# A change to a kernel

A Trainium2 kernel in raw Bass. Each change is traced through the code before it is run; then its result is given, and at the end why.

## The inputs

The reference program's inputs, by name, type and shape:

~~~text
x: float32 [6250, 256]
src: int32 [100000]
dst: int32 [100000]
edge_attr_64: float32 [100000, 64]
L0_gnn_eps: float32 []
L0_gnn_ee_w1: float32 [64, 256]
L0_gnn_ee_b1: float32 [256]
L0_gnn_ee_w2: float32 [256, 256]
L0_gnn_ee_b2: float32 [256]
L0_gnn_w1: float32 [256, 1024]
L0_gnn_b1: float32 [1024]
L0_gnn_g1: float32 [1024]
L0_gnn_be1: float32 [1024]
L0_gnn_w2: float32 [1024, 1024]
L0_gnn_b2: float32 [1024]
L0_gnn_g2: float32 [1024]
L0_gnn_be2: float32 [1024]
L0_gnn_w3: float32 [1024, 256]
L0_gnn_b3: float32 [256]
L0_gnn_bn_g: float32 [256]
L0_gnn_bn_b: float32 [256]
L1_gnn_W: float32 [256, 256]
L1_gnn_b: float32 [256]
L1_gnn_a_src: float32 [1, 8, 32]
L1_gnn_a_trg: float32 [1, 8, 32]
~~~

## The kernel

This version passes the check below. Parts that the changes do not touch are left out, as marked.

~~~python
from contextlib import ExitStack
import concourse.bass as bass
from concourse import mybir
F32, F16, I32, I16 = mybir.dt.float32, mybir.dt.float16, mybir.dt.int32, mybir.dt.int16
BF16 = mybir.dt.bfloat16
ALU = mybir.AluOpType
ACT = mybir.ActivationFunctionType
AX = mybir.AxisListType.X
PE, DVE = mybir.EngineType.PE, mybir.EngineType.DVE
P = 128
N, D, E, ED, H = 6250, 256, 100000, 64, 1024
TN = 125
NT = N // TN
CB = 4
BE = CB * P
RING = 4
NB = -(-E // (BE * RING)) * RING
NBP = NB + RING
NCH = NBP * CB
KH, KD = H // P, D // P
HEADS, HD = 8, 32
TW = D + HEADS
AW = D + 2 * HEADS
LN_EPS = 1e-5
SLOPE = 0.2
GUARD = 1e-10
WS = 64.0
PG = 5
WROWS = KD + KH + KH * D // H
FAR = -1.0e30
CAP = 87.0
def build(nc, t, out):
    with ExitStack() as ctx:
        keep = Memory(nc, ctx)
        dram = {
            "tab0": nc.dram_tensor("tab0_scratch", (N, 2 * D), F16, kind="Internal").ap(),
            "tab1": nc.dram_tensor("tab1_scratch", (N, TW), F32, kind="Internal").ap(),
            "x1": nc.dram_tensor("x1_scratch", (N, D), F32, kind="Internal").ap(),
            "sched": nc.dram_tensor("sched_scratch", (2, NBP + 4), I32, kind="Internal").ap(),
            "spans": nc.dram_tensor("spans_scratch", (NBP + 4, 2), I32, kind="Internal").ap(),
        }
        sb = {"cols_in": keep.sem("cols_in")}
        for name, shape, dt in [
            ("acc", [P, NT, 2 * D], F32),
            ("ident", [P, P], F32), ("iota16", [P, TN], F16),
            ("negbase", [P, NT], F32), ("nodeid", [P, NT], F32),
            ("st", [P, NT, 2 * HEADS], F32),
            ("lneps", [P, 1], F32), ("rstd0", [P, NT], F32), ("nmr0", [P, NT], F32),
            ("srcs", [P, NCH], I32),
        ]:
            sb[name] = keep.sb(name, shape, dt)
        with ExitStack() as first:
            layer0 = Memory(nc, first)
            for name, shape, dt in [
                ("w", [P, WROWS, 2, H], F16),
            ]:
                sb[name] = layer0.sb(name, shape, dt)
            with ExitStack() as edge_mlp:
                for name, shape, dt in [("ewa", [P, D], F16), ("ewb", [ED + 2, D], F16), ("dsts", [P, NCH + CB], F32)]:
                    sb[name] = Memory(nc, edge_mlp).sb(name, shape, dt)
                stale = prepare(nc, t, dram, sb)
                edges0(nc, t, dram, sb)
            nodes(nc, t, dram, sb, stale)
        maxima, selfmax, ctrg, x1_tail = edges1(nc, t, dram, sb, keep)
        finish(nc, t, dram, sb, maxima, selfmax, ctrg, x1_tail, out)
class Memory:
    def __init__(self, nc, ctx):
        self.nc, self.ctx, self.sems = nc, ctx, []
    def sb(self, name, shape, dt):
        return self.ctx.enter_context(self.nc.sbuf_tensor(name, shape, dt))
    def ps(self, name, shape, dt=F32):
        return self.ctx.enter_context(self.nc.psum_tensor(name, shape, dt))
    def sem(self, name):
        self.sems.append(self.ctx.enter_context(self.nc.semaphore(name)))
        return self.sems[-1]
def prepare(nc, t, dram, sb):
    with ExitStack() as ctx:
        m = Memory(nc, ctx)
        acc, rstd, nmr = sb["acc"], sb["rstd0"], sb["nmr0"]
        CH = NT // PG
        HALF = 112
        icol = m.sb("icol", [P, P], I32)
        idiag = m.sb("idiag", [P, P], I32)
        ineg = m.sb("ineg", [P, NT], I32)
        inode = m.sb("inode", [P, NT], I32)
        ithr = m.sb("ithr", [P, NT - 1], I32)
        thr = m.sb("thr", [P, NT - 1], F32)
        b2bc = m.sb("p_b2bc", [TN, D], F32)
        eps1 = m.sb("eps1", [P, 1], F32)
        er = m.sb("er", [P, D], F32)
        ebr = m.sb("ebr", [ED + 2, D], F32)
# ... lines 92 to 98 stand in the diff
        ext = m.sb("ext", [half, 4], F32)
        cmp_ = m.sb("cmp_", [half, 4, NT - 1], F32)
        tile = m.sb("tile", [half, 4], F32)
        sched_sb = m.sb("sched_sb", [half, 2, 2], I32)
        spans_sb = m.sb("spans_sb", [half, 2, 2], I32)
# ... lines 104 to 110 stand in the diff
        tb_ready, t_free = m.sem("tb_ready"), m.sem("t_free")
        tb_stored = [m.sem(f"tb_stored{s}") for s in range(2)]
        dve_chain = m.sem("p_dve_chain")
        sched_ready, stored = m.sem("sched_ready"), m.sem("p_stored")
        x_v = t["x"].rearrange("(t p) c -> p t c", p=TN)
        tb_v = dram["tab0"].rearrange("(t p) c -> p t c", p=TN)
        splits = (slice(0, HALF), slice(HALF, TN))
        def tiles(c):
            return slice(c * PG, (c + 1) * PG)
        block = ctx.enter_context(nc.Block())
        @block.sync
        def _(sp):
            sp.dma_start(drow[:], t["dst_flat"].rearrange("(p j e) -> p j e", p=half, j=2)).then_inc(ld_dst, 16)
            for c in range(CH):
                for rows in splits:
                    sp.dma_start(acc[rows, tiles(c), 0:D], x_v[rows, tiles(c), :]).then_inc(ld_x[c], 16)
            sp.dma_start(sb["srcs"][:], t["src_cols"]).then_inc(stored, 16)
            sp.wait_ge(sched_ready, 1)
            sp.sem_inc(sched_ready, -1)
            sp.dma_start(dram["spans"][1:NBP + 1].rearrange("(p j) c -> p (j c)", j=2), spans_sb[:].rearrange("p j c -> p (j c)")).then_inc(stored, 16)
            sp.dma_start(dram["spans"][0:1], spans_sb[0:1, 0, :]).then_inc(stored, 16)
            for p in range(2):
                line = dram["sched"][p]
                sp.dma_start(line[1:NBP + 1].rearrange("(p j) -> p j", j=2), sched_sb[:, p, :]).then_inc(stored, 16)
                sp.dma_start(line[0:1].unsqueeze(0), sched_sb[0:1, p, 0:1]).then_inc(stored, 16)
            for c in range(CH):
                sp.wait_ge(tb_ready, c + 1)
                for rows in splits:
                    sp.dma_start(tb_v[rows, tiles(c), :], tb[rows, c % 2]).then_inc(tb_stored[c % 2], 16)
            sp.wait_ge(stored, 112)
            for s in range(2):
                sp.wait_ge(tb_stored[s], 32 * (CH // 2))
        @block.gpsimd
        def _(pool):
            pool.iota(icol[:], [[1, P]], base=0, channel_multiplier=0).then_inc(iotas, 1)
            pool.iota(idiag[:], [[1, P]], base=0, channel_multiplier=-1).then_inc(iotas, 1)
            pool.iota(ineg[:], [[-TN, NT]], base=0, channel_multiplier=0).then_inc(iotas, 1)
            pool.iota(inode[:], [[TN, NT]], base=0, channel_multiplier=1).then_inc(iotas, 1)
# ... lines 149 to 162 stand in the diff
            act.dma_start(er[0:ED, :], t["L0_gnn_ee_w1"]).then_inc(ld_small, 16)
            act.dma_start(er[ED:2 * ED, :], t["L0_gnn_ee_w1"]).then_inc(ld_small, 16)
            act.dma_start(ebr[0:ED, :], t["L0_gnn_ee_w1"]).then_inc(ld_small, 16)
            act.dma_start(ebr[ED:ED + 2, :], t["L0_gnn_ee_b1"].partition_broadcast(2)).then_inc(ld_small, 16)
            act.dma_start(eps1[:], t["L0_gnn_eps"].partition_broadcast(P)).then_inc(ld_small, 16)
            def deviation(c):
                act.wait_ge(var_ready, c + 1)
                act.activation(rstd[0:TN, tiles(c)], mv[:, tiles(c), 1], ACT.Sqrt, bias=sb["lneps"][0:TN, :]).then_inc(sd_ready, 1)
            def normalised(c):
                act.wait_ge(coef_ready, c + 1)
                for k in range(c * PG, (c + 1) * PG):
                    h = acc[0:TN, k, 0:D]
                    ins = act.activation(h, h, ACT.Relu, bias=nmr[0:TN, k:k + 1], scale=rstd[0:TN, k:k + 1])
                ins.then_inc(norm_ready, 1)
            def high(c):
                act.wait_ge(t_ready, c + 1)
                if c >= 2:
                    act.wait_ge(tb_stored[c % 2], 32 * (c // 2))
                act.activation(tb[:, c % 2, :, 0:D], ht[:, c % 2], ACT.Copy).then_inc(hi_ready, 1)
            act.wait_ge(consts, 1)
            act.activation(acc[:, NT // 2:NT, D:2 * D], sb["lneps"][:].unsqueeze(2).broadcast_to([P, NT - NT // 2, D]), ACT.Copy, scale=0.0)
            for c in range(CH + 2):
                if c >= 2:
                    high(c - 2)
                if c < CH:
                    deviation(c)
                    normalised(c)
            act.wait_ge(eb_split, 1)
            act.sem_inc(eb_split, -1)
            act.dma_start(sb["ewb"][ED:ED + 1, :], ebh[ED:ED + 1, :]).then_inc(ewb_done, 16)
            act.wait_ge(ewb_done, 16)
        @block.vector
        def _(dve):
            def settled(ins):
                ins.then_inc(dve_chain, 1)
                dve.wait_ge(dve_chain, 1)
                dve.sem_inc(dve_chain, -1)
            settled(dve.memset(sb["lneps"][:], LN_EPS))
            dve.sem_inc(consts, 1)
            dve.wait_ge(iotas, 5)
            settled(dve.tensor_copy(sb["iota16"][:], icol[:, 0:TN]))
# ... lines 204 to 210 stand in the diff
                    ins = dve.bn_stats(stat[:, k, :], acc[0:TN, k, 0:D])
                settled(ins)
                for k in range(c * PG, (c + 1) * PG):
                    ins = dve.bn_aggr(mv[:, k, :], stat[:, k, :])
                ins.then_inc(var_ready, 1)
            def coefficients(c):
                dve.wait_ge(sd_ready, c + 1)
                settled(dve.reciprocal(rstd[0:TN, tiles(c)], rstd[0:TN, tiles(c)]))
                dve.scalar_tensor_tensor(out=nmr[0:TN, tiles(c)], in0=mv[:, tiles(c), 0], scalar=-1.0, in1=rstd[0:TN, tiles(c)],
                                         op0=ALU.mult, op1=ALU.mult).then_inc(coef_ready, 1)
            def own(c):
                h = acc[0:TN, tiles(c), 0:D]
                dve.wait_ge(t_ready, c + 1)
                settled(dve.scalar_tensor_tensor(out=h, in0=h, scalar=eps1[0:TN, :], in1=ht[:, c % 2], op0=ALU.mult, op1=ALU.add))
            def low(c):
                dve.wait_ge(hi_ready, c + 1)
                settled(dve.tensor_tensor(tb[:, c % 2, :, D:2 * D], ht[:, c % 2], tb[:, c % 2, :, 0:D], ALU.subtract))
                dve.sem_inc(tb_ready, 1)
                dve.sem_inc(t_free, 1)
            dve.wait_ge(ld_dst, 16)
            for j in range(2):
                settled(dve.tensor_reduce(ext[:, j:j + 1], drow[:, j, :], AX, ALU.min))
                settled(dve.tensor_reduce(ext[:, 2 + j:3 + j], drow[:, j, :], AX, ALU.max))
            dve.wait_ge(ld_small, 16 * 6)
            settled(dve.tensor_scalar(eps1[:], eps1[:], 1.0, None, ALU.add))
            settled(dve.tensor_copy(sb["ewa"][:], er[:]))
            settled(dve.tensor_copy(ebh[:], ebr[:]))
            settled(dve.tensor_tensor(sb["ewb"][:], ebr[:], ebh[:], ALU.subtract))
            dve.sem_inc(eb_split, 1)
            stats(0)
            coefficients(0)
            settled(dve.tensor_tensor(cmp_[:], ext[:].unsqueeze(2).broadcast_to([half, 4, NT - 1]),
                                      thr[0:half, :].unsqueeze(1).broadcast_to([half, 4, NT - 1]), ALU.is_ge))
            settled(dve.tensor_reduce(tile[:], cmp_[:], AX, ALU.add))
            settled(dve.tensor_copy(sched_sb[:, 0, :], tile[:, 0:2]))
            settled(dve.tensor_scalar(sched_sb[:, 1, :], tile[:, 2:4], 1.0, None, ALU.add))
            dve.tensor_copy(spans_sb[:], sched_sb[:].rearrange("p c j -> p j c")).then_inc(sched_ready, 1)
            for c in range(CH + 2):
                if c >= 2:
                    low(c - 2)
                if 1 <= c < CH:
                    own(c - 1)
                if c + 1 < CH:
                    stats(c + 1)
                    coefficients(c + 1)
            own(CH - 1)
    return range(m.sems[0].num, m.sems[-1].num + 1)
def one_hot16(dve, out, iota_ps, dsts, negbase, b, tile):
    at = dsts[:, bass.ds(CB * (b + 1), CB)].unsqueeze(2).broadcast_to([P, CB, TN])
    return dve.scalar_tensor_tensor(out=out, in0=at, scalar=negbase[:, bass.ds(tile, 1)],
                                    in1=iota_ps.unsqueeze(1).broadcast_to([P, CB, TN]),
                                    op0=ALU.add, op1=ALU.is_equal)
def tiles_of(nc, engine, table, b, n):
    why = "the schedule counts the tile bounds that a dst has passed: 0 to NT - 1, and one more for ends"
    both = []
    for part, least in ((0, 0), (1, 1)):
        _, v = nc.values_load_multi_w_load_instructions(
            table[0:1, part, bass.ds(b + 1, n)], engines=[engine], min_val=least, max_val=NT - 1 + part,
            skip_runtime_bounds_check_because=why)
        both.append(v)
    return list(zip(*both))
def edges0(nc, t, dram, sb):
    with ExitStack() as ctx:
        m = Memory(nc, ctx)
        acc, iota16, negbase, ewa, ewb = sb["acc"], sb["iota16"], sb["negbase"], sb["ewa"], sb["ewb"]
        srcs = sb["srcs"]
        dsts = sb["dsts"]
        DEEP = 6
        FULL, REST = divmod(NB, DEEP)
        table = sb["st"][0:1].rearrange("p t c -> p (t c)")[:, 0:2 * (NBP + 4)].bitcast(I32).rearrange("p (c n) -> p c n", c=2)
        rows = m.sb("rows", [P, DEEP, CB, 2 * D], F16)
        ea = m.sb("ea", [P, 2, BE], F32)
        eab = m.sb("eab", [P, 2, BE], F16)
        eah = m.sb("eah", [ED + 2, 2, BE], F16)
        rh = m.sb("rh", [P, 2, CB, D], F16)
        rl = m.sb("rl", [P, 2, CB, D], F16)
        hot = m.sb("hot", [P, 3, CB, TN], F16)
        w = sb["w"]
        centred = m.sb("centred", [P, H], F32)
        wsum = m.sb("wsum", [P, 1], F32)
        wneg = m.sb("wneg", [P, 1], F32)
        wmean = m.sb("wmean", [P, WROWS], F32)
        TURNS = (NB // RING - 1) // WROWS
        assert 1 + WROWS * TURNS == NB // RING
        mlp_ps = m.ps("mlp_ps", [P, 2, CB, D])
        sum_ps = m.ps("sum_ps", [TN, 3, 2 * D])
        iota_ps = m.ps("e_iota_ps", [P, TN])[:]
        ld_tab = m.sem("ld_tab")
        rows_ready = [m.sem(f"rows_ready{s}") for s in range(DEEP)]
        ea_ready = [m.sem(f"ea_ready{s}") for s in range(2)]
        ea_free = m.sem("ea_free")
        ones_ready = m.sem("ones_ready")
        ea_high = m.sem("ea_high")
        ea_split = m.sem("ea_split")
        mlp_done = m.sem("mlp_done")
        r_high = m.sem("r_high")
        r_split = m.sem("r_split")
        r_free = m.sem("r_free")
        rows_free = m.sem("rows_free")
        x_chain = m.sem("x_chain")
        hot_ready = m.sem("hot_ready")
        sum_done = m.sem("sum_done")
        xhot_ready = m.sem("xhot_ready")
        xsum_done = m.sem("xsum_done")
        chain_sem = m.sem("e_chain")
        w_loaded, w_taken = m.sem("w_loaded"), m.sem("w_taken")
        wneg_ready, w_centred, w_high, w_split = m.sem("wneg_ready"), m.sem("w_centred"), m.sem("w_high"), m.sem("w_split")
        w_chain = m.sem("w_chain")
        def whole(r):
            return w[:, bass.ds(r, 1)].rearrange("p a q n -> p (a q n)").bitcast(F32)
        def half(r, q):
            return w[:, bass.ds(r, 1), q, :].rearrange("p a n -> p (a n)")
        lines = m.sem("e_lines")
        block = ctx.enter_context(nc.Block())
        @block.sync
        def _(sp):
            sp.dma_start(table[:, :, 0:NBP + 1], dram["sched"][:, 0:NBP + 1].unsqueeze(0)).then_inc(ld_tab, 16)
            def load(b, s):
                eb = t["edge_t"][bass.ds(b, 1)].rearrange("a d e -> (a d) e")
                sp.dma_start(ea[0:ED, s, :], eb).then_inc(ea_ready[s], 16)
                sp.dma_start(ea[ED:P, s, :], eb).then_inc(ea_ready[s], 16)
            def turn(i):
                for u in range(RING):
                    sp.wait_ge(ea_free, 1)
                    sp.sem_inc(ea_free, -1)
                    load(RING * i + u + 1, (u + 1) % 2)
            def load_row(r):
                sp.dma_start(whole(r), t["w_rows"][bass.ds(r, 1)].rearrange("a p n -> (a p) n")).then_inc(w_loaded, 16)
            load(0, 0)
            sp.sem_inc(ea_free, 1)
            load_row(0)
            turn(0)
            with sp.Fori(0, WROWS - 1) as r:
                with sp.Fori(0, TURNS // 2) as k:
                    turn(TURNS * r + k + 1)
                sp.wait_ge(w_taken, 1)
                sp.sem_inc(w_taken, -1)
                load_row(r + 1)
                with sp.Fori(TURNS // 2, TURNS) as k:
                    turn(TURNS * r + k + 1)
            with sp.Fori(NB // RING - TURNS, NB // RING) as i:
                turn(i)
        @block.gpsimd
        def _(pool):
            pool.memset(eah[ED:ED + 2, :, :], 1.0).then_inc(ones_ready, 1)
            for b in range(NB):
                if b >= DEEP:
                    pool.wait_ge(rows_free, b - DEEP + 1)
                for k in range(CB):
                    c = CB * b + k
                    pool.indirect_dma_start(
                        rows[:, b % DEEP, k, :], None, dram["tab0"],
                        bass.IndirectOffsetOnAxis(ap=srcs[:, c:c + 1], axis=0),
                    ).then_inc(rows_ready[b % DEEP], 16)
        @block.scalar
        def _(act):
            def high_parts(s):
                act.wait_ge(ea_ready[s], 32)
                act.sem_inc(ea_ready[s], -32)
                act.activation(eab[:, s, :], ea[:, s, :], ACT.Copy).then_inc(ea_high, 1)
                act.activation(eah[0:ED, s, :], ea[0:ED, s, :], ACT.Copy).then_inc(ea_high, 1)
            def row(r):
                act.wait_ge(wneg_ready, 1)
                act.sem_inc(wneg_ready, -1)
                act.wait_ge(w_split, 1)
                act.sem_inc(w_split, -1)
                act.activation(centred[:], whole(r), ACT.Identity, bias=wneg[:], scale=WS).then_inc(w_centred, 1)
                act.wait_ge(w_centred, 1)
                act.sem_inc(w_centred, -1)
                act.activation(half(r, 0), centred[:], ACT.Copy).then_inc(w_high, 1)
            def turn():
                for u in range(RING):
                    s = u % 2
                    high_parts(1 - s)
                    act.wait_ge(mlp_done, 1)
                    act.sem_inc(mlp_done, -1)
                    act.wait_ge(r_free, 1)
                    act.sem_inc(r_free, -1)
                    act.activation(rh[:, s].rearrange("p k d -> p (k d)"), mlp_ps[:, s].rearrange("p k d -> p (k d)"),
                                   ACT.Relu).then_inc(r_high, 1)
            act.sem_inc(r_free, 2)
            act.sem_inc(w_split, 1)
            high_parts(0)
            turn()
            with act.Fori(0, WROWS) as r:
                with act.Fori(0, TURNS):
                    turn()
                row(r)
        @block.tensor
        def _(pe):
# ... lines 401 to 421 left out
            def body(tiles, i, u):
                s = u % 2
                edge_mlp(1 - s)
                lo, end = tiles[u]
# ... lines 426 to 436 left out
            with pe.Fori(0, FULL) as i:
                tiles = tiles_of(nc, PE, table, DEEP * i, DEEP)
                for u in range(DEEP):
                    body(tiles, i, u)
            tiles = tiles_of(nc, PE, table, DEEP * FULL, REST)
            for u in range(REST):
                body(tiles, FULL, u)
        @block.vector
        def _(dve):
# ... lines 446 to 449 left out
            def add(s, lo):
# ... lines 451 to 454 left out
                a = acc[0:TN, bass.ds(lo, 1), :].rearrange("p a c -> p (a c)")
                dve.tensor_tensor(a, a, sum_ps[:, s, :], ALU.add).then_inc(chain_sem, 1)
# ... lines 457 to 461 left out
            def add_extra(x):
                dve.wait_ge(xsum_done, 1)
                dve.sem_inc(xsum_done, -1)
                ax = acc[0:TN, bass.ds(x, 1), :].rearrange("p a c -> p (a c)")
                dve.tensor_tensor(ax, ax, sum_ps[:, 2, :], ALU.add).then_inc(x_chain, 1)
# ... lines 467 to 476 left out
            def advance(b, s, lo, end, following):
                with dve.If(end > lo + 1):
                    extra_hot(b - 1, end - 1)
                    add(1 - s, lo)
# ... lines 481 to 489 left out
                with dve.Else():
                    low_parts(1 - s)
                    low_activations(s)
                    add(1 - s, lo)
# ... lines 494 to 504 left out
            def turn(i):
                tiles = tiles_of(nc, DVE, table, RING * i - 1, RING + 2)
                for u in range(RING):
                    b, s = RING * i + u, u % 2
                    if u or not isinstance(i, int):
                        advance(b, s, *tiles[u], tiles[u + 2][0])
                    else:
                        low_parts(1 - s)
                        low_activations(s)
                        main_hot(b + 1, 1 - s, tiles[u + 2][0])
            def row_mean(r):
                dve.wait_ge(w_loaded, 16)
                dve.sem_inc(w_loaded, -16)
                dve.tensor_reduce(wsum[:], whole(r), AX, ALU.add).then_inc(w_chain, 1)
# ... lines 519 to 527 left out
            for _ in range(4):
# ... lines 529 to 535 left out
            add((NB - 1) % 2, lo)
# ... lines 537 to 541 left out
def nodes(nc, t, dram, sb, stale):
    with ExitStack() as ctx:
        m = Memory(nc, ctx)
        acc, ident, lneps, rstd0, nmr0 = sb["acc"], sb["ident"], sb["lneps"], sb["rstd0"], sb["nmr0"]
# ... lines 546 to 586 left out
        z_ps = [m.ps(f"z{j}_ps", [P, 2, 512]) for j in (1, 2)]
        tv_ps = m.ps("tv_ps", [P, 3, TN])
        hv_ps = m.ps("hv_ps", [P, 3, TN])
        y_ps = m.ps("y_ps", [P, D])
        gp_ps = m.ps("gp_ps", [P, 512])
# ... lines 592 to 594 left out
        def sem(n):
            return m.sem("n_" + n)
# ... lines 597 to 642 left out
        block = ctx.enter_context(nc.Block())
        @block.sync
        def _(sp):
            sp.dma_start(w2e[:], t["L0_gnn_ee_w2"].rearrange("(k p) n -> p k n", p=P)).then_inc(ld_w2e, 16)
            sp.dma_start(wt, t["L1_gnn_W_t"].rearrange("(k p) n -> p k n", p=P)).then_inc(ld_att, 16)
            sp.dma_start(waug[:, :, 0:D], t["L1_gnn_W"].rearrange("(k p) n -> p k n", p=P)).then_inc(ld_att, 16)
            sp.sem_inc(hx_free, 2)
            def body(i, p):
                if has(i, 2):
                    sp.wait_ge(hx_free, 1)
                    sp.sem_inc(hx_free, -1)
                    sp.dma_start(hx[:, p, 1, :], one(x_v, i - 2)).then_inc(hx_ready[p], 16)
                if has(i, 3):
                    sp.wait_ge(x1_ready, 1)
                    sp.sem_inc(x1_ready, -1)
                    sp.dma_start(one(x1_v, i - 3), x1[:]).then_inc(x1_stored, 16)
                if has(i, 4):
                    sp.wait_ge(prow_ready, 1)
                    sp.sem_inc(prow_ready, -1)
                    sp.dma_start(one(tab_v, i - 4), prow[:, 0:TW]).then_inc(prow_stored, 16)
            bodies(sp, body)
            sp.wait_ge(x1_stored, 16)
            sp.wait_ge(prow_stored, 16)
        @block.gpsimd
        def _(pool):
            def turnable(i, p):
                pool.tensor_copy(ur[:, p, :], acc[0:TN, bass.ds(i, 1), :].rearrange("p a c -> p (a c)")).then_inc(ur_ready, 1)
# ... lines 670 to 677 left out
            def folded(j):
                pool.wait_ge(sq_ready[j], 1)
                pool.sem_inc(sq_ready[j], -1)
                settled(pool.tensor_tensor(a[j][:, 0:4, :], a[j][:, 0:4, :], a[j][:, 4:8, :], ALU.add))
                settled(pool.tensor_tensor(a[j][:, 0:2, :], a[j][:, 0:2, :], a[j][:, 2:4, :], ALU.add))
                pool.tensor_tensor(ssq[j], a[j][:, 0, :], a[j][:, 1, :], ALU.add).then_inc(ssq_ready[j], 1)
            def body(i, p):
# ... lines 685 to 689 left out
                if has(i, 0):
                    pool.tensor_copy(acc[0:TN, bass.ds(i, 1), 0:TW].rearrange("p a c -> p (a c)"), zero[0:TN, :].broadcast_to([TN, TW]))
                if has(i, 0):
                    folded(0)
                if has(i, 3):
# ... lines 695 to 697 left out
                    pool.tensor_tensor(o[1 - p], o[1 - p], bc["bn_b"][:], ALU.add).then_inc(o_scaled, 1)
                if has(i, 2):
                    pool.wait_ge(h0_ready, 1)
                    pool.sem_inc(h0_ready, -1)
                    pool.tensor_tensor(hx[:, p, 0, :], hx[:, p, 0, :], bc["b3"][:], ALU.add).then_inc(hb_ready, 1)
# ... lines 703 to 708 left out
        @block.tensor
        def _(pe):
            def turn(i, p):
                pe.wait_ge(ur_ready, 1)
                pe.sem_inc(ur_ready, -1)
                for k in range(KD):
                    ins = pe.transpose(t_ps[:, k, :], ur[:, p, D + k * P:D + (k + 1) * P], ident[0:TN, 0:TN])
# ... lines 716 to 746 left out
            def make_h(i, p):
                pe.wait_ge(v1_read, 1)
                pe.sem_inc(v1_read, -1)
                for j in range(KD):
                    f = slice(j * P, (j + 1) * P)
                    pe.matmul(h_ps[:, j, :], w2e[:, 0, f], rt[:, 0, :], start=True, stop=False)
                    own = pe.matmul(h_ps[:, j, :], ur[:, p, f], ident[0:TN, 0:TN], start=False, stop=False)
                    if j == KD - 1:
                        own.then_inc(ur_free, 1)
# ... lines 756 to 780 left out
            def body(i, p):
# ... lines 782 to 795 left out
                if has(i, 4):
# ... lines 797 to 800 left out
                    for k in range(KD):
                        ins = pe.transpose(g_ps[:, k, :], h2[:, k * P:(k + 1) * P], ident[0:TN, 0:TN])
# ... lines 803 to 833 left out
        @block.scalar
        def _(act):
# ... lines 836 to 922 left out
        @block.vector
        def _(dve):
# ... lines 925 to 938 left out
            for j in range(2):
                ins = dve.tensor_reduce(csum[:, j:j + 1], y_ps[:, KH * j:KH * (j + 1)], AX, ALU.add)
# ... lines 941 to 945 left out
            def score_parts():
# ... lines 947 to 949 left out
                for c in range(2):
                    dve.tensor_tensor(att[:, :, c * HEADS:(c + 1) * HEADS], head[:],
                                      acol[:, c, :].unsqueeze(2).broadcast_to([P, KD, HEADS]), ALU.mult)
                settled(dve.tensor_copy(bcb, bcol[:].unsqueeze(2).broadcast_to([P, KD, TN])))
# ... lines 954 to 979 left out
            def scaled(j):
                dve.wait_ge(rstd_ready, 1)
                dve.sem_inc(rstd_ready, -1)
                dve.tensor_tensor(z[j][:], z[j][:], rstd[j][:].unsqueeze(1).broadcast_to([P, KH, TN]), ALU.mult).then_inc(zn_ready[j], 1)
# ... lines 984 to 999 left out
            def body(i, p):
                if has(i, 3):
# ... lines 1002 to 1005 left out
                    chained(dve.scalar_tensor_tensor(out=o[1 - p], in0=y_ps[0:TN, 0:D], scalar=1.0 / WS, in1=hx[:, 1 - p, 0, :],
                                                     op0=ALU.mult, op1=ALU.add))
# ... lines 1008 to 1029 left out
                if has(i, 3):
# ... lines 1031 to 1034 left out
                    chained(dve.scalar_tensor_tensor(out=x1[:], in0=o[1 - p], scalar=0.0, in1=hx[:, 1 - p, 1, :],
                                                     op0=ALU.max, op1=ALU.add))
# ... lines 1037 to 1056 left out
                if has(i, 4):
# ... lines 1058 to 1063 left out
                    chained(dve.scalar_tensor_tensor(out=prow[:], in0=p_ps, scalar=1.0 / WS, in1=baug[:], op0=ALU.mult, op1=ALU.add))
# ... lines 1065 to 1089 left out
def spans_of(nc, engine, table, b, n):
    why = "the schedule counts the tile bounds that a dst has passed: 0 to NT - 1, and one more for ends"
    _, v = nc.values_load_multi_w_load_instructions(
# ... lines 1093 to 1096 left out
def edges1(nc, t, dram, sb, keep):
# ... lines 1098 to 1101 left out
    with ExitStack() as ctx:
        m = Memory(nc, ctx)
        acc, iota16, negbase, nodeid, ident, st = (
            sb["acc"], sb["iota16"], sb["negbase"], sb["nodeid"], sb["ident"], sb["st"])
        KT = TN + 1
        TC = 2 * HEADS
        PAIR = RING // 2
        DEEP = 2 * RING
# ... lines 1110 to 1132 left out
        ht_ps = [m.ps(f"ht{s}_ps", [P, CB, TC]) for s in range(2)]
        used_ps = m.ps("a_used_ps", [1, 1])
        sum_ps = [m.ps(f"sum{s}_ps", [TN, TW]) for s in range(3)]
        p_ps = m.ps("p_ps", [P, CB, HEADS])
        iota_ps = m.ps("iota_ps", [P, TN])
# ... lines 1138 to 1171 left out
        def await_(eng, sem, i, u, k=0, n=1):
# ... lines 1173 to 1179 left out
        block = ctx.enter_context(nc.Block())
        @block.sync
        def _(sp):
            dst_rows = t["dst_flat"].rearrange("(b r e) -> b (r e)", r=PAIR, e=BE)
            def load(pair, h):
                sp.dma_start(dstb[:, h * PAIR:(h + 1) * PAIR, :].rearrange("p r e -> p (r e)"),
                             dst_rows[bass.ds(pair, 1)].broadcast_to([P, PAIR * BE])).then_inc(dstb_ready[h], 16)
            load(0, 0)
            sp.dma_start(table[:, 0:NBP + 1, :], dram["spans"][0:NBP + 1, :].unsqueeze(0)).then_inc(ld_tab, 16)
            load(1, 1)
            x1_v, fits = dram["x1"].rearrange("(t p) c -> p t c", p=TN), 2 * D - TW
            tab_v = dram["tab1"].rearrange("(t p) c -> p t c", p=TN)
            def load_x1(tiles):
                sp.dma_start(acc[0:TN, tiles, TW:2 * D], x1_v[:, tiles, 0:fits]).then_inc(ld_x1, 16)
                sp.dma_start(x1_tail[:, tiles, :], x1_v[:, tiles, fits:D]).then_inc(ld_x1, 16)
            def load_self(tile):
                sp.dma_start(hs[:], tab_v[:, bass.ds(tile, 1), 0:D].rearrange("p a c -> p (a c)")).then_inc(hs_ready, 16)
            load_self(NT - 1)
            load_x1(slice(LAST + 1, NT))
            for b in range(NB):
                i, u = divmod(b, RING)
                sp.wait_ge(rows_ready[b % DEEP], 16 * CB * (b // DEEP + 1))
                sp.sem_inc(rows_in, 1)
                if i < LAST and u % PAIR == 1:
                    sp.wait_ge(dstb_free, b // PAIR + 1)
                    load(2 * (i + 1) + u // PAIR, u // PAIR)
                if u == 1:
                    sp.wait_ge(hs_free, i + 1)
                    load_self(i)
                if u == 2:
                    load_x1(slice(i, i + 1))
            sp.wait_ge(ld_x1, 32 * (LAST + 2))
        @block.gpsimd
        def _(pool):
            for b in range(NB):
                if b == 1:
                    pool.dma_start(dsts[:], t["dst_cols"]).then_inc(ld_dst, 16)
                if b >= DEEP:
                    pool.wait_ge(rows_free, b - DEEP + 1)
                for k in range(CB):
                    c = CB * b + k
                    pool.indirect_dma_start(
                        rows[:, b % DEEP, k, :], None, dram["tab1"],
                        bass.IndirectOffsetOnAxis(ap=srcs[:, c:c + 1], axis=0),
                    ).then_inc(rows_ready[b % DEEP], 16)
        @block.scalar
        def _(act):
            act.activation(tiny[:], sb["lneps"][0:1, :], ACT.Exp)
            def exponents(s, row):
                act.activation(feat[:, row, :, D:TW], d[:, s], ACT.Exp)
                act.activation(p_ps[:], d[:, s], ACT.Exp).then_inc(p_ready, 1)
            def scaled(tile, heads):
                for h in heads:
                    f = slice(h * HD, (h + 1) * HD)
                    ins = act.activation(hs[:, f], hs[:, f], ACT.Copy,
                                         scale=pself[:, bass.ds(tile, 1), h:h + 1].rearrange("p a c -> p (a c)"))
                if HEADS - 1 in heads:
                    ins.then_inc(hs_scaled, 1)
            def loaded():
                act.wait_ge(hs_ready, 16)
                act.sem_inc(hs_ready, -16)
            act.wait_ge(self_in, 1)
            act.sem_inc(self_in, -1)
            act.activation(pself[:], eself[:], ACT.Exp).then_inc(self_exp, 1)
            act.wait_ge(d_ready, 1)
            act.sem_inc(d_ready, -1)
            exponents(0, 0)
            act.wait_ge(self_exp, 1)
            loaded()
            scaled(NT - 1, range(HEADS))
            def body(i, u):
                s = u % 2
                if has(i, u, 1):
                    await_(act, d_ready, i, u)
                    exponents(1 - s, (u + 1) % RING)
                if u:
                    if u == 1:
                        loaded()
                    scaled(i, range(HEADS)[3 * (u - 1):3 * u])
            rounds(act, body)
        @block.tensor
        def _(pe):
# ... lines 1262 to 1284 left out
            def prepared(s, row, lo, end):
                targets(ht_ps[s], row, lo, True)
                other_targets(ht_ps[s], lo, end)
                pe.matmul(used_ps[:], ident[:, 0:1], ident[:, 0:1], start=True, stop=True).then_inc(ht_done, 1)
            pe.wait_ge(smax_in, 1)
            pe.sem_inc(smax_in, -1)
            pe.transpose(sum_ps[0][0:HEADS, 0:TN], part[:], ident[0:TN, 0:TN]).then_inc(smax_turned, 1)
# ... lines 1292 to 1328 left out
        @block.vector
        def _(dve):
# ... lines 1331 to 1349 left out
            def summed(u, slot, s):
                return dve.tensor_tensor(e[:, u], slot_of(slot)[:, :, D:TW], ht_ps[s][:, :, 0:HEADS], ALU.add)
            def shifted(u, s):
                return dve.tensor_tensor(d[:, s], e[:, u], ht_ps[s][:, :, HEADS:TC], ALU.subtract)
            def weighted(u, slot):
                p = p_ps[:].unsqueeze(3).broadcast_to([P, CB, HEADS, HD])
                return dve.tensor_tensor(feat[:, u, :, 0:D].rearrange("p k (h f) -> p k h f", h=HEADS),
                                         slot_of(slot)[:, :, 0:D].rearrange("p k (h f) -> p k h f", h=HEADS), p, ALU.mult)
            def add(slot, tile):
                a = acc[0:TN, bass.ds(tile, 1), 0:TW].rearrange("p a c -> p (a c)")
                return dve.tensor_tensor(a, a, sum_ps[slot][:], ALU.add)
            def add_self(tile):
                dve.wait_ge(hs_scaled, 1)
                dve.sem_inc(hs_scaled, -1)
                a = acc[0:TN, bass.ds(tile, 1), 0:D].rearrange("p a c -> p (a c)")
                dve.tensor_tensor(a, a, hs[:], ALU.add).then_inc(hs_free, 1)
            def edge_hot(slot, b, tile):
                at = dsts[:, bass.ds(CB * (b + 1), CB)].unsqueeze(2).broadcast_to([P, CB, TN])
                return dve.scalar_tensor_tensor(out=hot[:, slot], in0=at, scalar=negbase[:, bass.ds(tile, 1)],
                                                in1=iota_ps[:].unsqueeze(1).broadcast_to([P, CB, TN]),
                                                op0=ALU.add, op1=ALU.is_equal)
            def extra_hot(b, x):
                edge_hot(RING, b, x).then_inc(xhot_ready, 1)
            def add_extra(x):
                dve.wait_ge(xsum_done, 1)
                dve.sem_inc(xsum_done, -1)
                return add(2, x)
# ... lines 1377 to 1388 left out
            settled(dve.tensor_scalar(diag[:], ident[0:HEADS, 0:HEADS], smax_col[:], None, ALU.mult))
# ... lines 1390 to 1398 left out
            settled(dve.tensor_tensor(ctrg[:], st[0:TN, :, HEADS:TC], smax[0:TN, :].unsqueeze(1).broadcast_to([TN, NT, HEADS]), ALU.add))
# ... lines 1400 to 1405 left out
            settled(dve.tensor_tensor(eself[:], st[0:TN, :, 0:HEADS], st[0:TN, :, HEADS:TC], ALU.add))
# ... lines 1407 to 1423 left out
            settled(dve.tensor_copy(acc[0:TN, :, D:TW], pself[:]))
            def body_of(spans, half):
                def body(i, u):
# ... lines 1427 to 1429 left out
                    def usual():
# ... lines 1431 to 1454 left out
                        if has(i, u, -1):
                            await_(dve, sum_done, i, u)
                            if has(i, u, 3):
                                add(1 - s, spans[u][0]).then_inc(ht_free, 1)
                            else:
                                settled(add(1 - s, spans[u][0]))
# ... lines 1461 to 1486 left out
            for _ in range(1):
# ... lines 1488 to 1500 left out
            settled(add((NB - 1) % 2, lo))
# ... lines 1502 to 1507 left out
def finish(nc, t, dram, sb, maxima, selfmax, ctrg, x1_tail, out):
    with ExitStack() as ctx:
        m = Memory(nc, ctx)
        acc, ident = sb["acc"], sb["ident"]
# ... lines 1512 to 1517 left out
        FB = 5
        steps = NT // FB
        turn_ps = m.ps("turn_ps", [1, P])
        top_ps = m.ps("top_ps", [P, 1])
# ... lines 1522 to 1529 left out
        block = ctx.enter_context(nc.Block())
        @block.sync
        def _(sp):
            out_v = out.rearrange("(t p) c -> p t c", p=TN)
            for i in range(steps):
                tiles = slice(i * FB, (i + 1) * FB)
                sp.wait_ge(out_ready, i + 1)
                for rows in (slice(0, HALF), slice(HALF, TN)):
                    sp.dma_start(out_v[rows, tiles, :], acc[rows, tiles, 0:D]).then_inc(out_stored, 16)
            sp.wait_ge(out_stored, 32 * steps)
        @block.scalar
        def _(act):
            act.wait_ge(exp_in, 1)
            act.sem_inc(exp_in, -1)
            act.activation(g[:], c[:], ACT.Exp).then_inc(exp_ready, 1)
            act.wait_ge(g_ready, 1)
            for i in ON_ACT:
                for k in range(i * FB, (i + 1) * FB):
                    for h in range(HEADS):
                        a = acc[0:TN, k, h * HD:(h + 1) * HD]
                        ins = act.activation(a, a, ACT.Copy, scale=g[:, k, h:h + 1])
                ins.then_inc(normed, 1)
        @block.tensor
        def _(pe):
            pe.wait_ge(mx_ready, 1)
            pe.sem_inc(mx_ready, -1)
            pe.transpose(turn_ps[:], mx[:], ident[:]).then_inc(turned, 1)
            pe.wait_ge(mrow_ready, 1)
            pe.sem_inc(mrow_ready, -1)
            pe.matmul(top_ps[:], ones[:], mrow[:], start=True, stop=True).then_inc(top_done, 1)
        @block.vector
        def _(dve):
# ... lines 1562 to 1580 left out
            settled(dve.scalar_tensor_tensor(out=g[:], in0=g[:], scalar=GUARD, in1=acc[0:TN, :, D:TW], op0=ALU.mult, op1=ALU.add))
# ... lines 1582 to 1584 left out
            for i in range(steps):
                tiles = slice(i * FB, (i + 1) * FB)
                a = acc[0:TN, tiles, 0:D]
# ... lines 1588 to 1590 left out
                else:
                    settled(dve.tensor_tensor(a4, a4, g[:, tiles, :].unsqueeze(3).broadcast_to([TN, FB, HEADS, HD]), ALU.mult))
                dve.tensor_tensor(a[:, :, 0:fits], a[:, :, 0:fits], acc[0:TN, tiles, TW:2 * D], ALU.add)
                dve.tensor_tensor(a[:, :, fits:D], a[:, :, fits:D], x1_tail[:, tiles, :], ALU.add).then_inc(out_ready, 1)
# ... lines 1595 to 1624 left out
~~~

## The check

Each version is built for the chip and then run in the instruction-level simulator with its race detector on. The run must end, and the outputs must be finite and agree with the reference within bounds. A version can fail by a data race, a semaphore race, a deadlock, NaN or inf, wrong values, a read of memory that it has not written, or a refusal by the build. The simulator fills memory that was never written with NaN and refuses most reads of bytes that still belong to an earlier tile.

## Change 1, to the kernel above

~~~diff
--- before.py
+++ after.py
@@ -92,7 +92,8 @@
         ebh = m.sb("ebh", [ED + 2, D], F16)
         stat = m.sb("stat", [TN, NT, 6], F32)
         mv = m.sb("mv", [TN, NT, 2], F32)
-        ht = m.sb("ht", [TN, 2, PG, D], F32)
+        ht = m.ps("ht_ps", [TN, 2, 6, D])[:, :, 0:PG, :]
+        row1 = m.sb("row1", [1, TN], F32)
         tb = m.sb("tb", [TN, 2, PG, 2 * D], F16)
         half = NBP // 2
         drow = m.sb("drow", [half, 2, BE], I32)
@@ -104,7 +105,7 @@
         ld_x = [m.sem(f"ld_x{c}") for c in range(CH)]
         ld_small, ld_dst, cols_in = m.sem("ld_small"), m.sem("ld_dst"), sb["cols_in"]
         iotas = m.sem("iotas")
-        consts = m.sem("consts")
+        consts, ident_ready = m.sem("consts"), m.sem("ident_ready")
         eb_split, ewb_done = m.sem("eb_split"), m.sem("ewb_done")
         var_ready, sd_ready, coef_ready = m.sem("var_ready"), m.sem("sd_ready"), m.sem("coef_ready")
         norm_ready, t_ready, hi_ready = m.sem("norm_ready"), m.sem("t_ready"), m.sem("hi_ready")
@@ -149,14 +150,20 @@
             pool.iota(ithr[:], [[TN, NT - 1]], base=TN, channel_multiplier=0).then_inc(iotas, 1)
             pool.dma_start(sb["dsts"][:], t["dst_cols"]).then_inc(cols_in, 16)
             pool.memset(acc[:, 0:NT // 2, D:2 * D], 0.0)
-            pool.wait_ge(ld_small, 16 * 6)
+            pool.wait_ge(cols_in, 16)
+        @block.tensor
+        def _(pe):
+            pe.wait_ge(ident_ready, 1)
+            pe.wait_ge(ld_small, 16 * 6)
             for c in range(CH):
-                pool.wait_ge(norm_ready, c + 1)
+                pe.wait_ge(norm_ready, c + 1)
                 if c >= 2:
-                    pool.wait_ge(t_free, c - 1)
-                pool.tensor_tensor(ht[:, c % 2], acc[0:TN, tiles(c), 0:D], b2bc[:].unsqueeze(1).broadcast_to([TN, PG, D]),
-                                   ALU.add).then_inc(t_ready, 1)
-            pool.wait_ge(cols_in, 16)
+                    pe.wait_ge(t_free, c - 1)
+                for k in range(PG):
+                    out = ht[:, c % 2, k, :]
+                    pe.matmul(out, sb["ident"][0:TN, 0:TN], acc[0:TN, c * PG + k, 0:D], start=True, stop=False)
+                    ins = pe.matmul(out, row1[:], b2bc[0:1, :], start=False, stop=True)
+                ins.then_inc(t_ready, 1)
         @block.scalar
         def _(act):
             act.dma_start(b2bc[:], t["L0_gnn_ee_b2"].partition_broadcast(TN)).then_inc(ld_small, 16)
@@ -204,7 +211,9 @@
             settled(dve.tensor_copy(sb["negbase"][:], ineg[:]))
             settled(dve.tensor_copy(sb["nodeid"][:], inode[:]))
             settled(dve.tensor_copy(thr[:], ithr[:]))
+            dve.memset(row1[:], 1.0)
             settled(dve.tensor_scalar(sb["ident"][:], idiag[:], 0.0, None, ALU.is_equal))
+            dve.sem_inc(ident_ready, 1)
             def stats(c):
                 dve.wait_ge(ld_x[c], 32)
                 for k in range(c * PG, (c + 1) * PG):
~~~

### Trace

1. Hunks in order.
   - `ht` moves from SBUF `[TN, 2, PG, D]` F32 to PSUM `ht_ps` `[TN, 2, 6, D]`, viewed as `0:PG`. `row1` `[1, TN]` F32 is new.
   - Semaphore `ident_ready` is new.
   - Pool loses its loop over `ht` and keeps `pool.wait_ge(cols_in, 16)`. A PE stream now writes `ht` with two matmuls per tile and increments `t_ready`.
   - DVE sets `row1` to 1.0 and increments `ident_ready` after building `ident`.
   - `own`, `high` and `low` are unchanged in text, but now read PSUM.

2. PSUM geometry. One slot is 6 × 256 × 4 = 6144 bytes, which is three banks, so `ht_ps` is 12288 bytes, six of eight banks. Slot 0 holds k=0,1 in bank 0, k=2,3 in bank 1 and k=4 in bank 2. Slot 1 starts at bank 3 with the same layout. Each matmul output is 256 fp32, 1024 bytes, and never crosses a bank. No other `m.ps` is printed in `prepare`, and SBUF shrinks by 10240 bytes less 500. Space closes.

3. Does `start=True` on k=1 spoil k=0, which shares its bank? For k=0 the identity matmul starts the group and the `row1` matmul adds to it. Only then does k=1 clear the bank's bits. The Trainium skill's PSUM page says bits are cleared, not data, and k=0 gets no later accumulation. The sums stay intact.

4. Operands. `ident[0:TN, 0:TN]` (125×125) against `acc[0:TN, k, 0:D]` (125×256) gives 125×256. `row1` (1×125) against `b2bc[0:1, :]` (1×256) gives the same shape. All are F32 in SBUF, and the output is fp32 PSUM. The value is h + b2, as before. `own` has in0 in SBUF and in1 in PSUM. `low` has one PSUM input and one SBUF input, and writes SBUF. `high` reads 1280 PSUM elements on ScalarE. Each VectorE instruction has one PSUM tensor, so the operands are legal.

5. Who writes the new inputs? `dve.memset(row1[:], 1.0)` has no increment of its own. The `ident` instruction follows it in the strict FIFO and is settled before `dve.sem_inc(ident_ready, 1)`. PE waits `ident_ready` 1. `b2bc` is one of six loads on `ld_small`, and PE waits 96. `acc` comes through `norm_ready` c+1, incremented on the last activation of the chunk. These reads are covered.

6. Slot reuse. At c=0 and c=1 there is no wait. At c=2 PE waits `t_free` 1, from `low(0)`. At c=9 it waits 8, from `low(7)`. `low(c)` waits `hi_ready` c+1, so `high(c)` has finished, and `own(c)` precedes `low(c)` in the DVE order: iteration c+1 calls `own(c)` and iteration c+2 calls `low(c)`. PE therefore cannot overwrite a slot that is being read. `own(c)` overwrites h only after `t_ready`, on the last matmul, and matmuls complete in program order. No write race on `ht` or h is visible.

7. Deadlock? ACT runs `normalised(0)` and `normalised(1)` before `high(0)`. PE needs only `norm_ready` 1 for chunk 0. DVE in iteration 1 runs `own(0)`, then `stats(2)` and `coefficients(2)`. In iteration 2 it runs `low(0)`, which needs `high(0)`, which needs `t_ready` 1. The waits descend in c, so there is no cycle. At the end, `own(9)` waits `t_ready` 10, which needs `t_free` 8 from `low(7)` in iteration 9. `own(9)` comes after `low(9)` in program order only if the loop has already called it.

8. Correction to steps 6 and 7 for the last chunk: `1 <= c < CH` calls `own(0)` to `own(8)`. Iterations 10 and 11 run `low(8)` and `low(9)`, and the trailing `own(CH - 1)` comes after `low(9)`. No PE write follows chunk 9, so neither the slot nor progress suffers.

9. Do two engines now touch one bank at once? ACT `high(c)` waits `t_ready` c+1 and reads all of `ht[:, c % 2]`. DVE `own(c)` waits the same `t_ready` c+1 and reads the same slot. Take c=0: ACT has finished `normalised(1)` and meets `act.wait_ge(t_ready, 1)`. DVE has finished `coefficients(1)` in iteration 0 and meets `dve.wait_ge(t_ready, 1)` in iteration 1. Both are released by one increment, and both read banks 0 to 2, partitions 0 to 124.
   Does any other edge order them? `high(0)` needs only `normalised(1)`, which needs `coef_ready` 2, issued before `own(0)`. `own(0)` waits for nothing from `high(0)`; only `low(0)` waits `hi_ready`. Neither order is enforced.

10. The middle trip c=4: `high(4)` follows `normalised(5)`, which needs `coefficients(5)`, done in DVE iteration 4. `own(4)` runs in iteration 5 after `low(3)`, which needs `high(3)`. Again nothing stands between `own(4)` and `high(4)`. For c=9 `own` follows `low(9)`, so that one is ordered. Chunks 0 to 8 are exposed. With `ht` in SBUF two readers were harmless. The PSUM page says that a ScalarE read and a VectorE read of one bank × quadrant at once raise `PSUM_COLLISION`, even between reads, and return wrong data. Each read spans 1280 elements per partition, so overlap is likely.

11. Removed Pool loop. `pool.memset(acc[:, 0:NT // 2, D:2 * D], 0.0)` has no increment. Formerly a later Pool instruction carried `t_ready`; now no later engine instruction on Pool increments anything, and the next block's DVE `add` reads and writes those columns. Whether the end of a `Block` waits for engine completion is not printed, and the Trainium skill does not say. This stays a secondary doubt of the same kind.

12. Semaphores. `ident_ready` lies inside `m.sems`, so the returned `stale` range includes it. The lines that use `stale` are left out. `t_ready` still has one producer and ten increments, so its waits keep their meaning.

13. Weighing. Arithmetic, shapes, slot reuse and progress close. The fault that stands is the unordered pair `own(c)` on VectorE and `high(c)` on ScalarE reading the same PSUM banks, met first at chunk 0. The unsignalled memset ranks behind it. The forecast is a PSUM bank conflict, with the reservation that the detector may let two reads pass.

Verdict before the run: it fails with a data race (chance of passing: 42 in 100).

### Result

The version failed with a data race.

~~~text
PsumBankConflict: PSUM bank conflict (core 0): Activation READ(ht_ps) and the earlier DVE READ(ht_ps) both use PSUM bank 0, partitions 0-31, and nothing orders them: the earlier instruction is DVE instruction #45 and engine Activation is only synchronized with DVE instructions through #44.
Prior Instruction I-470 : DVE TensorScalarPtr wait:S[t_ready]>=1 out=[dt.float32@acc_set:[[25600, 125], [512, 5], [1, 256]]] in=[dt.float32@acc_set:[[25600, 125], [512, 5], [1, 256]], dt.float32@eps1_set:[[1, 125], [1, 1]], dt.float32@ht_ps_set:[[3072, 125], [1, 1280]]] op0=AluOpType.mult reverse0=False op1=AluOpType.add reverse1=False apply_transpose=False is_tensor_scalar_addr=False is_scalar_tensor_tensor=True is_tensor_tensor_scan=False negate_second_output=False  update:S[p_dve_chain]++1
Current Instruction I-274 : ACT Activation wait:S[t_ready]>=1 out=[dt.float16@tb_set:[[5120, 125], [512, 5], [1, 256]]] in=[dt.float32@ht_ps_set:[[3072, 125], [1, 1280]], 0, 1, 0] func=ActivationFunctionType.Copy  update:S[hi_ready]++1
~~~

## Trying a fix

Step 9 found it: DVE #45 (I-470) is `own(0)`, I-274 is `high(0)`, and both wait `t_ready` 1 and read `ht_ps` bank 0, partitions 0-31; Activation knows DVE only through #44. A repair must order the pair; `hi_ready` already signals the ScalarE read.

~~~diff
--- before.py
+++ after.py
@@ -231,4 +231,5 @@
                 h = acc[0:TN, tiles(c), 0:D]
                 dve.wait_ge(t_ready, c + 1)
+                dve.wait_ge(hi_ready, c + 1)
                 settled(dve.scalar_tensor_tensor(out=h, in0=h, scalar=eps1[0:TN, :], in1=ht[:, c % 2], op0=ALU.mult, op1=ALU.add))
             def low(c):
~~~

`own(c)` now starts after `high(c)`, for every chunk. No cycle appears: `high(c)` follows `normalised(c + 1)`, whose `coefficients(c + 1)` precede `own(c)` on DVE, and its `tb` slot comes from `low(c - 2)`, also earlier. PE rewrites a slot only after `low`, hence after both readers. `hi_ready` is never lowered in `prepare`, so a second wait is harmless. The remaining risk is the Pool memset of `acc`, which no longer has a later signal behind it. Chance of passing: 82 in 100.

The patched version passed the check.

The run confirms that `hi_ready`, waited for in `own`, removes the conflict; the patched version was not run on a chip. The patch cures the fault: VectorE reads the slot only after ScalarE has read it, while PE keeps writing `ht` in PSUM. It gives up the overlap of `own(c)` with `high(c)`. The forecast's Pool memset is unchanged, but a later signal does stand behind it: `pool.memset(eah[ED:ED + 2, :, :], 1.0).then_inc(ones_ready, 1)` in `edges0`. The wait for `ones_ready` is in left-out lines. The forecast's "`high(c)` follows `normalised(c + 1)`" stops at c=8; for c=9, `low(9)` already waits for `high(9)` before `own(9)`.

## Why change 1 failed

The deciding rule is in the Trainium skill's PSUM page: two engines may not use one bank × quadrant at once, reads against reads included. Before the change `ht` was in SBUF, where ScalarE and VectorE have separate read ports, so one shared wait was enough. A chip would be harmed where the reads overlap, since the page measures `PSUM_COLLISION` and wrong data (not run).

The trace in hindsight. Steps 9 and 10 decided it, and they hold. The message ends step 13's reservation that "the detector may let two reads pass".

Step 6's "`own(c)` precedes `low(c)`" fails only for c=9, as step 8 says, and `prepare` has no PE write after that chunk. Step 8 also settles the condition that step 7 leaves open: `own(9)` always comes after `low(9)`. The recounts hold: 12288 bytes, six banks, 96 on `ld_small`, `t_free` 8 at c=9.

Step 11's "now no later engine instruction on Pool increments anything" holds only inside `prepare`: the memset of `eah` in `edges0` increments `ones_ready`. The check accepted the patched version, whose edit leaves Pool alone, but the order of the `acc` memset on a chip stays open, since neither the block's end nor the wait for `ones_ready` is printed. Step 12 left `stale` to omitted lines.

To carry over. When a buffer moves from SBUF to PSUM, list every pair of engines that read or write it and, where both touch one bank and quadrant, find what orders the two. A wait that both readers share on the producer does not order them.
